# A change to a kernel

A Trainium2 kernel in raw Bass. Each change is traced through the code before it is run; then its result is given, and at the end why.

## The inputs

From the reference program:

~~~python
kernel_name = 'mk_conv_seq_d2_conv_nhwc256_4ca787'
~~~

The reference program's inputs, by name, type and shape:

~~~text
x: float32 [4, 64, 256, 256]
L0_conv_z: float32 [1, 256, 33]
L0_conv_Xw1: float32 [33, 64]
L0_conv_Xb1: float32 [64]
L0_conv_Xw2: float32 [64, 64]
L0_conv_Xb2: float32 [64]
L0_conv_Xw3: float32 [64, 64]
L0_conv_Xb3: float32 [64]
L0_conv_Xwo: float32 [64, 64]
L0_conv_Xfreq: float32 [1, 64]
L0_conv_Yw1: float32 [33, 64]
L0_conv_Yb1: float32 [64]
L0_conv_Yw2: float32 [64, 64]
L0_conv_Yb2: float32 [64]
L0_conv_Yw3: float32 [64, 64]
L0_conv_Yb3: float32 [64]
L0_conv_Ywo: float32 [64, 64]
L0_conv_Yfreq: float32 [1, 64]
L0_conv_bias: float32 [64]
L1_conv_weights: float32 [64, 256, 256]
L1_conv_gamma: float32 [64]
L1_conv_beta: float32 [64]
~~~

## The kernel

This version passes the check below. Parts that the changes do not touch are left out, as marked.

~~~python
import math
from contextlib import ExitStack
import concourse.bass as bass
import numpy as np
from concourse import mybir
F32 = mybir.dt.float32
F32R = mybir.dt.float32r
ALU = mybir.AluOpType
ACT = mybir.ActivationFunctionType
P = 128
BLOCKS = 2
SIDE = P * BLOCKS
# ... lines 13 to 16 left out
COL_ZT, COL_W1 = 0, SIDE
# ... lines 18 to 22 left out
ROUND_MAGIC = 1.5 * 2.0 ** 23
TWO_PI_BELOW = float(np.nextafter(np.float32(2.0 * math.pi), np.float32(0.0)))
WARM_FIRST, WARM_LAYER, WARM_TOEPLITZ = 4, 2, 24
# ... lines 26 to 35 stand in the diff
    def __init__(self, body, place):
        self.body, self.place = body, place
    def static(self):
        return isinstance(self.body, int)
    def number(self, offset=0):
        return self.body * UNROLL + (self.place + offset)
    def channel(self, offset=0):
        return self.body * (UNROLL // 2) + (self.place // 2 + offset)
    def trail(self, lag):
        return Step(self.body, self.place - lag)
    def first_of_channel(self):
        return self.place % 2 == 0
    def half(self):
        return self.place % 2
    def slot(self, n):
        return self.place % n
    def ring(self, n):
        return self.place // 2 % n
    def turns_gone(self, n):
        return self.body * (UNROLL // (2 * n)) + self.place // 2 // n
    def turn(self, n):
        return self.body * (UNROLL // (2 * n)) + (self.place // 2 // n + 1)
def run_steps(engine, pairs, fill, last_lag, stage):
    for s in range(fill):
        stage(Step(s // UNROLL, s % UNROLL))
    with engine.Fori(fill // UNROLL, pairs // UNROLL) as body:
        for place in range(UNROLL):
            stage(Step(body, place))
    for s in range(pairs, pairs + last_lag + 1):
        stage(Step(s // UNROLL, s % UNROLL))
def build(nc, x, xt, wt, params, out):
    CH, IMGS = xt.shape[0], xt.shape[2]
    PAIR = IMGS // 2
    PAIRS = CH * 2
    assert IMGS == 4 and PAIRS % UNROLL == 0
    GROUPS = IMGS * BLOCKS
    XR = 4
    NPARAM = params.shape[1]
    def active(st):
        return not st.static() or 0 <= st.number() < PAIRS
    def starts(st):
        return st.first_of_channel() and active(st)
    def ending(st, count):
        return st.static() and PAIRS - count <= st.number() < PAIRS
    def last_pair(st):
# ... lines 81 to 92 stand in the diff
    def wait_chan(eng, sem, st, offset):
        if not st.static() or st.channel(offset) > 0:
            eng.wait_ge(sem, st.channel(offset))
    with ExitStack() as ctx:
        def sb(name, shape, dt=F32):
            return ctx.enter_context(nc.sbuf_tensor(name, shape, dt))
        def ps(name, shape):
            return ctx.enter_context(nc.psum_tensor(name, shape, F32))
        def sem(name):
            return ctx.enter_context(nc.semaphore(name))
        pad_dram = nc.dram_tensor("filters_padded", [2, CH, PAD], F32, kind="Internal")
        own_dram = nc.dram_tensor("partition_moments", [XR, 2 * P], F32, kind="Internal")
        par = sb("par", [P, NPARAM])
# ... lines 106 to 110 left out
        xt_sb = sb("xt_sb", [P, XR, IMGS, BLOCKS, SIDE])
        x_sb = sb("x_sb", [P, 4, BLOCKS, PAIR, SIDE])
        xh = sb("xh", [P, 4, PAIR, SIDE], F32R)
        xl = sb("xl", [P, 4, PAIR, SIDE], F32R)
        toep_whole = sb("toep_whole", [P, XR, 2, SIDE])
        toep = sb("toep", [P, 2, 2, 2, SIDE], F32R)
        uh = sb("uh", [P, 2, BLOCKS, PAIR, SIDE], F32R)
        ul = sb("ul", [P, 2, BLOCKS, PAIR, SIDE], F32R)
        z_sb = sb("z_sb", [P, XR, 2, BLOCKS, PAIR, SIDE])
        out_sb = sb("out_sb", [P, 4, BLOCKS, PAIR, SIDE])
        zh = sb("zh", [P, 2, BLOCKS, PAIR, SIDE], F32R)
        zl = sb("zl", [P, 2, BLOCKS, PAIR, SIDE], F32R)
        w_sb = sb("w_sb", [P, 2, BLOCKS, SIDE])
        wh = sb("wh", [P, 2, BLOCKS, SIDE], F32R)
        wl = sb("wl", [P, 2, BLOCKS, SIDE], F32R)
# ... lines 126 to 128 left out
        own = sb("own", [P, XR, 2])
        everyone = sb("everyone", [P, 2, 2 * P + 2])
# ... lines 131 to 139 left out
        gain = sb("gain", [P, XR, 1])
        offset = sb("offset", [P, XR, 1])
        shift = sb("shift", [P, XR, GROUPS])
        early = [z_sb[:, i].rearrange("p c k b w -> p (c k b w)") for i in range(XR)]
# ... lines 144 to 153 stand in the diff
        const_ready = sem("const_ready")
        layer_done = sem("layer_done")
        reduced = sem("reduced")
# ... lines 157 to 161 left out
        xt_landed = [sem(f"xt_landed{i}") for i in range(XR)]
        x_landed = [sem(f"x_landed{i}") for i in range(4)]
# ... lines 164 to 171 stand in the diff
        xl_ready = sem("xl_ready")
        wh_ready = sem("wh_ready")
        wl_ready = sem("wl_ready")
        u_done = sem("u_done")
        uh_ready = sem("uh_ready")
        ul_ready = sem("ul_ready")
        y_done = sem("y_done")
        z_ready = sem("z_ready")
        zh_ready = sem("zh_ready")
        zl_ready = sem("zl_ready")
        c_done = sem("c_done")
        c_half_done = sem("c_half_done")
        bn_ready = sem("bn_ready")
        red_ready = sem("red_ready")
        shifted = sem("shifted")
        mean_in = sem("mean_in")
        averaged = sem("averaged")
        neg_mean_ready = sem("neg_mean_ready")
        gathered = sem("gathered")
        spread = [sem(f"spread{i}") for i in range(2)]
# ... lines 192 to 200 left out
        shift_ready = sem("shift_ready")
        norm_done = sem("norm_done")
# ... lines 203 to 205 left out
        stored = [sem(f"stored{i}") for i in range(4)]
# ... lines 207 to 216 left out
        def chan_value(kind, st):
            return par[:, bass.ds(st.channel(COL_CHAN + kind * CH), 1)]
        def z_parts(zs):
            if last_pair(zs):
# ... lines 221 to 227 stand in the diff
            for start, end, landed in ((0, COL_W2, first_landed), (COL_W2, COL_DECAY, weights_landed),
                                       (COL_DECAY, NPARAM, rest_landed)):
                sp.dma_start(par[:, start:end], params[:, start:end]).then_inc(landed, 16)
            def load_xt(m, slot):
                sp.dma_start(xt_sb[:, slot, :, :, :].rearrange("p b k h -> p (b k h)"),
                             xt[m, :, :, :, :].rearrange("p b k h -> p (b k h)"))\
                    .then_inc(xt_landed[slot], 16)
            def load_x(m, h, slot):
                sp.dma_start(x_sb[:, slot, :, :, :].rearrange("p k b w -> p (k b w)"),
                             x[m, :, h, :, :, :].rearrange("p k b w -> p (k b w)"))\
                    .then_inc(x_landed[slot], 16)
            def load_w(m, slot):
                sp.dma_start(w_sb[:, slot, :, :].rearrange("p k w -> p (k w)"),
                             wt[m, :, :, :].rearrange("p k w -> p (k w)"))\
                    .then_inc(w_landed[slot], 16)
# ... lines 243 to 257 left out
            def stage(st):
                done = st.trail(LAG_STORE)
                if active(done):
                    m, h = done.channel(), done.half()
                    normed = z_sb[:, done.ring(XR), h] if ending(done, 4) else out_sb[:, done.slot(4)]
                    if ending(done, 2):
                        for k in range(BLOCKS - h):
                            sp.wait_ge(last_done, BLOCKS * h + k + 1)
# ... lines 266 to 268 left out
                    else:
                        wait(sp, norm_done, done, 1)
                        sp.dma_start(out[m, :, h, :, :, :].rearrange("p k b w -> p (k b w)"),
                                     normed.rearrange("p k b w -> p (k b w)"))\
# ... lines 273 to 279 stand in the diff
                    wait_chan(sp, wl_ready, ws, -1)
                    load_w(ws.channel(), ws.ring(2))
                xs = st.trail(LAG_LOAD_X)
                if active(xs):
                    wait(sp, z_ready, xs, -3)
                    load_x(xs.channel(), xs.half(), xs.slot(4))
                ts = st.trail(LAG_LOAD_XT)
                if starts(ts) and not (ts.static() and ts.channel() < 2):
                    wait(sp, u_done, ts, -2 * XR + 2)
                    load_xt(ts.channel(), ts.ring(XR))
            run_steps(sp, PAIRS, 2 * UNROLL, LAG_STORE, stage)
            for i in range(4):
                sp.wait_ge(stored[i], 16 * (CH // 2 - i // 2))
            sp.wait_ge(last_stored, 16 * 3)
        @block.gpsimd
        def _(pool):
            nc.gpsimd.memset(filt[:, 0:P], 0.0).then_inc(const_ready, 1)
# ... lines 297 to 300 left out
            def shift_means(ms):
                r = ms.ring(XR)
                wait(pool, red_ready, ms, 2)
                wait(pool, bn_ready, ms, 2)
                means = stat[:, r].rearrange("p g (b s) -> p (g b) s", b=PAIR)[:, :, 1]
                nc.gpsimd.tensor_tensor(means, means, red[:, r], ALU.add).then_inc(shifted, 1)
            def inverse_deviation(vs):
                r = vs.ring(XR)
                wait_chan(pool, veps_ready, vs, 1)
                nc.gpsimd.tensor_tensor(rstd[:, r], veps[:, r], minus_half[:, :], ALU.pow).then_inc(rstd_ready, 1)
            def late_gain_and_offset(vs):
                r, m = vs.ring(XR), vs.channel()
                turn = m - (CH - 3) + 1
                pool.wait_ge(rstd_ready, m + 1)
                nc.gpsimd.tensor_tensor(gain[:, r], rstd[:, r], chan_column(1, m), ALU.mult).then_inc(late_gain, 1)
                pool.wait_ge(late_gain, turn)
                pool.wait_ge(neg_mean_ready, m + 1)
                nc.gpsimd.tensor_tensor(offset[:, r], neg_mean[:, r], gain[:, r], ALU.mult).then_inc(late_scaled, 1)
# ... lines 319 to 375 stand in the diff
            inverse_deviation(Step(0, PAIRS - 2))
        @block.scalar
        def _(act):
            act.wait_ge(const_ready, 4)
            nc.scalar.activation(sine_loaded[:, :], minus_half[:, :], ACT.Sin)
            for layer in range(3):
# ... lines 382 to 388 stand in the diff
                    act.wait_ge(reduced, 5 * layer + 4 + 2 * i)
                    nc.scalar.activation(hid[:, half], part[:, half], ACT.Sin, scale=TWO_PI_BELOW)\
                        .then_inc(hid_ready, 1)
            def round_u(us):
                if active(us):
                    wait(act, u_done, us, 1)
# ... lines 395 to 480 stand in the diff
                rows = z_sb[:, r, 1, k, b]
                g = (BLOCKS + k) * PAIR + b
                return nc.scalar.activation(rows, rows, ACT.Identity, bias=shift[:, r, g:g + 1], scale=gain[:, r])
# ... lines 484 to 486 left out
            nc.scalar.dma_start(out[CH - 1, :, 1, 1, :, :].rearrange("p b w -> p (b w)"),
                                z_sb[:, r, 1, 1].rearrange("p b w -> p (b w)")).then_inc(last_stored_act, 16)
            act.wait_ge(last_stored_act, 16)
        @block.tensor
        def _(pe):
            def mm(o, a, b, start, stop):
                return nc.tensor.matmul(o, a, b, start=start, stop=stop)
            def keep_warm(count):
                for _ in range(count):
                    mm(ps_c[:, 0], ones[:, :], ones[:, :].unsqueeze(1).broadcast_to([P, SIDE * PAIR // P, P]), True, True)
            pe.wait_ge(const_ready, 4)
# ... lines 498 to 517 stand in the diff
                for a in range(BLOCKS):
                    for h in range(a + 1):
                        cols = slice(P * (a - h), P * (a - h + 1))
                        t_h, t_l = toep[:, t, 0, 0, cols], toep[:, t, 0, 1, cols]
                        mm(ps_z[:, a], t_h, uh[:, s, h], h == 0, False)
                        mm(ps_z[:, a], t_h, ul[:, s, h], False, False)
                        last = mm(ps_z[:, a], t_l, uh[:, s, h], False, h == a)
                last.then_inc(y_done, 1)
            def product_c(cs, bank, blocks=range(BLOCKS), between=None):
                wait_chan(pe, wl_ready, cs, 1)
                wait(pe, zl_ready, cs, 1)
                w = cs.ring(2)
                high, low = z_parts(cs)
                for a in blocks:
                    for k in range(BLOCKS):
# ... lines 533 to 535 left out
                        last = mm(bank[:, a], w_l, high[:, k], False, k == BLOCKS - 1)
                        if between is not None and k == 0:
                            between(CH - 2)
                if BLOCKS - 1 in blocks:
# ... lines 540 to 584 stand in the diff
                pe.wait_ge(mean_in, m + 1)
                mm(ps_avg[:, 0, 2 * (m % 2):2 * (m % 2) + 2], ones[:, :].bitcast(F32), own[:, m % XR], True, True).then_inc(averaged, 1)
            def average_last():
                pe.wait_ge(mean_in, CH)
# ... lines 589 to 591 left out
                mm(ps_avg[:, 0, 2:4], ones[:, :].bitcast(F32), own[:, (CH - 1) % XR], True, True).then_inc(averaged, 1)
            def average_moment(m):
                pe.wait_ge(moment_in, m - (CH - 2) + 1)
# ... lines 595 to 607 stand in the diff
        def _(dve):
            dve.wait_ge(first_landed, 16)
            nc.vector.tensor_scalar(freq_turns[:, :], par[:, COL_FREQ:COL_FREQ + 1], 1.0 / (2.0 * math.pi),
                                    None, ALU.mult).then_inc(reduced, 1)
            dve.wait_ge(reduced, 1)
            nc.vector.tensor_scalar(bias_turns[:, :], par[:, COL_BIAS:COL_BIAS + 3], freq_turns[:, 0:1],
# ... lines 614 to 620 stand in the diff
                    if i == 0:
                        dve.wait_ge(reduced, 5 * layer + 2)
                    else:
                        dve.wait_ge(second_arg, layer + 1)
                    nc.vector.tensor_scalar(turns[:, half], arg[:, half], ROUND_MAGIC, ROUND_MAGIC,
                                            ALU.add, ALU.subtract).then_inc(reduced, 1)
# ... lines 627 to 629 left out
                    nc.vector.tensor_tensor(part[:, half], arg[:, half], turns[:, half], ALU.subtract)\
                        .then_inc(reduced, 1)
            dve.wait_ge(rest_landed, 16)
# ... lines 633 to 639 stand in the diff
                e, r = vs.ring(2), vs.ring(XR)
                dve.wait_ge(spread[e], vs.turn(2) * 16)
                everyones = everyone[:, e].rearrange("p (n two) -> p two n", two=2)
# ... lines 643 to 645 left out
                wait_chan(dve, mean_stat_ready, vs, 1)
                nc.vector.memset(spacer[:, :], 0.0)
                nc.vector.bn_aggr(mean_var[:, e], mean_stat[:, e]).then_inc(totals_ready, 1)
                wait_chan(dve, totals_ready, vs, 1)
                wait_chan(dve, var_sum_ready, vs, 1)
# ... lines 651 to 654 left out
            def gain_and_offset(vs):
                r = vs.ring(XR)
                wait_chan(dve, neg_mean_ready, vs, 1)
                wait_chan(dve, rstd_ready, vs, 1)
                nc.vector.tensor_scalar(gain[:, r], rstd[:, r], chan_value(1, vs), None, ALU.mult)\
                    .then_inc(gain_ready, 1)
                wait_chan(dve, gain_ready, vs, 1)
                nc.vector.tensor_scalar(offset[:, r], neg_mean[:, r], gain[:, r], chan_value(2, vs),
                                        ALU.mult, ALU.add).then_inc(offset_ready, 1)
            def mean_of_partition(ms):
                r = ms.ring(XR)
                wait_chan(dve, shifted, ms, 1)
                nc.vector.memset(spacer[:, :], 0.0)
                nc.vector.bn_aggr(own[:, r], stat[:, r].rearrange("p g s -> p (g s)"))\
                    .then_inc(mean_in, 1)
            def whole_z(zs):
                r, h = zs.ring(XR), zs.half()
                dve.wait_ge(x_landed[zs.slot(4)], zs.turn(2) * 16)
                wait(dve, norm_done, zs, 1 - 2 * XR)
                wait(dve, y_done, zs, 1)
                nc.vector.scalar_tensor_tensor(
                    out=z_sb[:, r, h].rearrange("p k b w -> p (k b w)"),
                    in0=x_sb[:, zs.slot(4)].rearrange("p k b w -> p (k b w)"),
                    scalar=chan_value(0, zs), in1=ps_z[:, :, :, :].rearrange("p k b w -> p (k b w)"),
                    op0=ALU.mult, op1=ALU.add).then_inc(z_ready, 1)
            def reduce_block(cs, bank, k, b):
                r, h = cs.ring(XR), cs.half()
                g = (h * BLOCKS + k) * PAIR + b
                return nc.vector.tensor_tensor_reduce(
                    products[:, cs.slot(2), k, b], z_sb[:, r, h, k, b], bank[:, k, b],
                    1.0 / math.sqrt(SIDE), 0.0, ALU.mult, ALU.add, red[:, r, g:g + 1])
            def reduce_rows(cs, bank):
                wait(dve, c_done, cs, 1)
                for k in range(BLOCKS):
                    for b in range(PAIR):
                        last = reduce_block(cs, bank, k, b)
                last.then_inc(red_ready, 1)
            def statistics(zs):
                wait(dve, z_ready, zs, 1)
                r, h = zs.ring(XR), zs.half()
                for k in range(BLOCKS):
# ... lines 696 to 729 stand in the diff
            def deviation_of_means(vs):
                r, e = vs.ring(XR), vs.ring(2)
# ... lines 732 to 743 left out
            def whole_variance(vs, count):
                r, e = vs.ring(XR), vs.ring(2)
                dve.wait_ge(averaged, count)
                dve.wait_ge(var_sum_ready, vs.channel(1))
                nc.vector.tensor_scalar(veps[:, r], ps_avg[:, 1, e:e + 1], var_sum[:, e], None, ALU.add)\
                    .then_inc(veps_ready, 1)
            def norm_rows(vs, h, k, b):
                r, g = vs.ring(XR), (h * BLOCKS + k) * PAIR + b
                rows = z_sb[:, r, h, k, b]
                return nc.vector.tensor_scalar(rows, rows, gain[:, r], shift[:, r, g:g + 1], ALU.mult, ALU.add)
# ... lines 754 to 760 stand in the diff
            for k, b in ((0, 0), (0, 1), (1, 0)):
                reduce_block(end[1], ps_c, k, b)
            deviation_of_means(before)
            mean_and_variance(before)
            reduce_block(end[1], ps_c, 1, 1).then_inc(red_ready, 1)
# ... lines 766 to 775 stand in the diff
            dve.wait_ge(red_ready, PAIRS - 1)
            dve.wait_ge(bn_ready, PAIRS)
            means = stat[:, r].rearrange("p g (b s) -> p (g b) s", b=PAIR)[:, :, 1]
# ... lines 779 to 781 left out
            nc.vector.bn_aggr(own[:, r], stat[:, r].rearrange("p g s -> p (g s)")).then_inc(mean_in, 1)
# ... lines 783 to 824 left out
    for col, name in ((COL_W2, "w2"), (COL_W3, "w3"), (COL_WO, "wo")):
# ... lines 826 to 843 left out
~~~

## The check

Each version is built for the chip and then run in the instruction-level simulator with its race detector on. The run must end, and the outputs must be finite and agree with the reference within bounds. A version can fail by a data race, a semaphore race, a deadlock, NaN or inf, wrong values, a read of memory that it has not written, or a refusal by the build. The simulator fills memory that was never written with NaN and refuses most reads of bytes that still belong to an earlier tile.

## Change 1, to the kernel above

~~~diff
--- before.py
+++ after.py
@@ -26,10 +26,9 @@
 UNROLL = 8
 LOAD_AHEAD = 4
 LAG_T = 1
-LAG_W, LAG_U, LAG_Z, LAG_RED = 2, 2, 3, 4
-LAG_MEAN = 6
-LAG_SPREAD, LAG_TOTAL, LAG_POWER, LAG_NORM = 7, 8, 9, 10
-LAG_LOAD_XT, LAG_LOAD_T, LAG_LOAD_W, LAG_LOAD_X = 1, 3, 3, 5
+LAG_W, LAG_U, LAG_Z, LAG_PARTS, LAG_RED = 3, 2, 3, 4, 5
+LAG_MEAN, LAG_GATHER, LAG_SPREAD, LAG_TOTAL, LAG_NORM = 6, 7, 8, 10, 11
+LAG_LOAD_XT, LAG_LOAD_T, LAG_LOAD_W, LAG_LOAD_X = 1, 2, 5, 5
 LAG_STORE = LOAD_AHEAD + LAG_NORM + 1
 END_STEPS = 1
 class Step:
@@ -81,12 +80,8 @@
         return st.static() and st.number() == PAIRS - 1
     def first_channel(st):
         return st.static() and st.channel() == 0
-    def toeplitz_step(st):
-        if st.static() and 2 <= st.number() <= 3:
-            return st.trail(0 if st.number() == 2 else LAG_T + 1)
-        return st.trail(LAG_T)
-    def second_pair(st):
-        return st.static() and st.number() == 1
+    def late(st):
+        return st.static() and st.number() >= PAIRS
     def wait(eng, sem, st, offset):
         if not st.static() or st.number(offset) > 0:
             eng.wait_ge(sem, st.number(offset))
@@ -144,10 +139,10 @@
         filt = early[2][:, 0:PAD]
         arg, turns, part, hid = (early[3][:, i * SIDE:(i + 1) * SIDE] for i in range(4))
         HALVES = [slice(P * i, P * (i + 1)) for i in range(2)]
-        ps_u = ps("ps_u", [P, BLOCKS, PAIR, SIDE])
+        ps_u = ps("ps_u", [P, 2, BLOCKS, PAIR, SIDE])
         ps_z = ps("ps_z", [P, BLOCKS, PAIR, SIDE])
         ps_c = ps("ps_c", [P, BLOCKS, PAIR, SIDE])
-        ps_avg = ps("ps_avg", [P, 2, SIDE * PAIR])
+        ps_avg = ps_u[:, 1].rearrange("p k b w -> p k (b w)")
         first_landed = sem("first_landed")
         weights_landed = sem("weights_landed")
         rest_landed = sem("rest_landed")
@@ -164,8 +159,8 @@
         t_landed = [sem(f"t_landed{i}") for i in range(XR)]
         w_landed = [sem(f"w_landed{i}") for i in range(2)]
         first_s_landed = sem("first_s_landed")
-        first_sh_ready = sem("first_sh_ready")
-        first_sl_ready = sem("first_sl_ready")
+        th_right_ready = sem("th_right_ready")
+        tl_right_ready = sem("tl_right_ready")
         th_ready = sem("th_ready")
         tl_ready = sem("tl_ready")
         xh_ready = sem("xh_ready")
@@ -221,7 +216,7 @@
                 return uh[:, 0], ul[:, 0]
             return zh[:, zs.slot(2)], zl[:, zs.slot(2)]
         def u_bank(us):
-            return ps_c if second_pair(us) else ps_u
+            return ps_u[:, us.slot(2)]
         block = ctx.enter_context(nc.Block())
         @block.sync
         def _(sp):
@@ -273,7 +268,7 @@
                             .then_inc(stored[done.slot(4)], 16)
                 ts = st.trail(LAG_LOAD_T)
                 if starts(ts) and not first_channel(ts):
-                    wait(sp, u_done, ts, -2 * XR + 2)
+                    wait(sp, y_done, ts, -2 * XR + 1)
                     load_toeplitz(ts.channel(), ts.ring(XR))
                 ws = st.trail(LAG_LOAD_W)
                 if starts(ws) and not (ws.static() and ws.channel() < 1):
@@ -319,57 +314,65 @@
                 pool.wait_ge(late_scaled, turn)
                 nc.gpsimd.tensor_tensor(offset[:, r], offset[:, r], chan_column(2, m), ALU.add)\
                     .then_inc(late_offset, 1)
-            def stage(st):
-                ms = st.trail(LAG_MEAN)
-                if starts(ms) and not ending(ms, 4):
-                    shift_means(ms)
-                def low_toeplitz(ts, parts):
-                    t = ts.ring(2)
-                    wait_chan(pool, th_ready, ts, 1)
-                    nc.gpsimd.tensor_tensor(toep[:, t, parts, 1], toep_whole[:, ts.ring(XR), parts],
-                                            toep[:, t, parts, 0].bitcast(F32), ALU.subtract)\
-                        .then_inc(tl_ready, 1)
-                ts = toeplitz_step(st)
-                if starts(ts):
-                    if first_channel(ts):
-                        pool.wait_ge(first_sh_ready, 1)
-                        nc.gpsimd.tensor_tensor(toep[:, 0, 1, 1], toep_whole[:, 0, 1],
-                                                toep[:, 0, 1, 0].bitcast(F32), ALU.subtract)\
-                            .then_inc(first_sl_ready, 1)
-                    elif ts.static() and ts.channel() == 1:
-                        pass
-                    else:
-                        low_toeplitz(ts, slice(0, 2))
-                if active(st):
-                    wait(pool, xh_ready, st, 1)
-                    r, h = st.ring(XR), st.half()
-                    nc.gpsimd.tensor_tensor(xl[:, st.slot(4)], xt_sb[:, r, PAIR * h:PAIR * (h + 1), 0],
-                                            xh[:, st.slot(4)].bitcast(F32), ALU.subtract)\
-                        .then_inc(xl_ready, 1)
-                if starts(ts) and first_channel(ts):
-                    low_toeplitz(ts, slice(0, 1))
-                elif starts(ts) and ts.static() and ts.channel() == 1:
-                    low_toeplitz(ts, slice(0, 2))
-                ws = st.trail(LAG_W)
-                if starts(ws):
-                    r = ws.ring(2)
-                    wait_chan(pool, wh_ready, ws, 1)
-                    nc.gpsimd.tensor_tensor(wl[:, r], w_sb[:, r], wh[:, r].bitcast(F32),
-                                            ALU.subtract).then_inc(wl_ready, 1)
-                vs = st.trail(LAG_POWER)
-                if starts(vs) and not ending(vs, 6):
-                    inverse_deviation(vs)
+            def low_toeplitz(ts, part, high, low):
+                t = ts.ring(2)
+                wait_chan(pool, high, ts, 1)
+                nc.gpsimd.tensor_tensor(toep[:, t, part, 1], toep_whole[:, ts.ring(XR), part],
+                                        toep[:, t, part, 0].bitcast(F32), ALU.subtract).then_inc(low, 1)
+            def low_x(xs):
+                wait(pool, xh_ready, xs, 1)
+                r, h = xs.ring(XR), xs.half()
+                nc.gpsimd.tensor_tensor(xl[:, xs.slot(4)], xt_sb[:, r, PAIR * h:PAIR * (h + 1), 0],
+                                        xh[:, xs.slot(4)].bitcast(F32), ALU.subtract).then_inc(xl_ready, 1)
+            def low_z(zs):
+                wait(pool, zh_ready, zs, 1)
+                r, h = zs.ring(XR), zs.half()
+                high, low = z_parts(zs)
+                nc.gpsimd.tensor_tensor(low, z_sb[:, r, h], high.bitcast(F32), ALU.subtract)\
+                    .then_inc(zl_ready, 1)
+            def low_w(ws):
+                r = ws.ring(2)
+                wait_chan(pool, wh_ready, ws, 1)
+                nc.gpsimd.tensor_tensor(wl[:, r], w_sb[:, r], wh[:, r].bitcast(F32),
+                                        ALU.subtract).then_inc(wl_ready, 1)
+            def late_stage(st):
+                if st.number() == PAIRS:
+                    low_z(Step(0, PAIRS - 4))
+                    shift_means(Step(0, PAIRS - 6))
+                    inverse_deviation(Step(0, PAIRS - 10))
+                elif st.number() == PAIRS + 1:
+                    inverse_deviation(Step(0, PAIRS - 8))
                 zs = st.trail(LAG_Z)
                 if last_pair(zs):
                     inverse_deviation(Step(0, PAIRS - 6))
                     late_gain_and_offset(Step(0, PAIRS - 6))
                 if active(zs):
-                    wait(pool, zh_ready, zs, 1)
-                    r, h = zs.ring(XR), zs.half()
-                    high, low = z_parts(zs)
-                    nc.gpsimd.tensor_tensor(low, z_sb[:, r, h], high.bitcast(F32), ALU.subtract)\
-                        .then_inc(zl_ready, 1)
-            run_steps(pool, PAIRS, 2 * UNROLL, LAG_MEAN - 3, stage)
+                    low_z(zs)
+            def stage(st):
+                if late(st):
+                    late_stage(st)
+                    return
+                zs = st.trail(LAG_PARTS)
+                if active(zs):
+                    low_z(zs)
+                if st.first_of_channel():
+                    low_x(st)
+                    if first_channel(st):
+                        low_x(st.trail(-1))
+                    low_toeplitz(st, 1, th_right_ready, tl_right_ready)
+                    if not first_channel(st):
+                        low_x(st.trail(-1))
+                    ms, vs = st.trail(LAG_MEAN), st.trail(LAG_TOTAL)
+                    if active(ms):
+                        shift_means(ms)
+                    if active(vs):
+                        inverse_deviation(vs)
+                else:
+                    low_toeplitz(st.trail(LAG_T), 0, th_ready, tl_ready)
+                    ws = st.trail(LAG_W)
+                    if active(ws):
+                        low_w(ws)
+            run_steps(pool, PAIRS, 2 * UNROLL, 3, stage)
             shift_means(Step(0, PAIRS - 4))
             inverse_deviation(Step(0, PAIRS - 4))
             late_gain_and_offset(Step(0, PAIRS - 4))
@@ -382,7 +385,7 @@
                 act.wait_ge(layer_done, 2 * layer + 2)
                 if layer == 0:
                     act.wait_ge(bias_turns_ready, 1)
-                nc.scalar.activation(arg[:, HALVES[1]], ps_u[:, 1, 0, 0:P], ACT.Identity,
+                nc.scalar.activation(arg[:, HALVES[1]], ps_u[:, 0, 1, 0, 0:P], ACT.Identity,
                                      bias=bias_turns[:, layer:layer + 1], scale=freq_turns[:, 0:1])\
                     .then_inc(second_arg, 1)
                 for i, half in enumerate(HALVES):
@@ -395,86 +398,122 @@
                     wait(act, y_done, us, -1)
                     nc.scalar.activation(uh[:, us.slot(2)], u_bank(us)[:, :, :, :], ACT.Copy)\
                         .then_inc(uh_ready, 1)
-            def stage(st):
-                filling = st.static() and st.number() <= 4
-                if filling:
-                    round_u(st.trail(LAG_U))
-                def high_toeplitz(ts):
-                    r = ts.ring(XR)
-                    parts = slice(0, 2)
-                    if first_channel(ts):
-                        parts = slice(0, 1)
-                        act.wait_ge(first_s_landed, 16)
-                        nc.scalar.activation(toep[:, 0, 1, 0], toep_whole[:, 0, 1], ACT.Copy)\
-                            .then_inc(first_sh_ready, 1)
+            def high_x(xs):
+                r, h = xs.ring(XR), xs.half()
+                if h == 0:
+                    act.wait_ge(xt_landed[r], xs.turn(XR) * 16)
+                wait(act, u_done, xs, -3)
+                nc.scalar.activation(xh[:, xs.slot(4)], xt_sb[:, r, PAIR * h:PAIR * (h + 1), 0],
+                                     ACT.Copy).then_inc(xh_ready, 1)
+            def high_right_toeplitz(ts):
+                r = ts.ring(XR)
+                if first_channel(ts):
+                    act.wait_ge(first_s_landed, 16)
+                else:
                     act.wait_ge(t_landed[r], ts.turn(XR) * 16)
-                    wait(act, y_done, ts, -2)
-                    nc.scalar.activation(toep[:, ts.ring(2), parts, 0], toep_whole[:, r, parts], ACT.Copy)\
-                        .then_inc(th_ready, 1)
-                ts = toeplitz_step(st)
-                if active(st):
-                    r, h = st.ring(XR), st.half()
-                    if h == 0:
-                        act.wait_ge(xt_landed[r], st.turn(XR) * 16)
-                    wait(act, u_done, st, -3)
-                    nc.scalar.activation(xh[:, st.slot(4)], xt_sb[:, r, PAIR * h:PAIR * (h + 1), 0],
-                                         ACT.Copy).then_inc(xh_ready, 1)
-                if starts(ts):
-                    high_toeplitz(ts)
-                ws = st.trail(LAG_W)
-                if starts(ws):
-                    r = ws.ring(2)
-                    act.wait_ge(w_landed[r], ws.turn(2) * 16)
-                    wait(act, c_done, ws, -2)
-                    nc.scalar.activation(wh[:, r], w_sb[:, r], ACT.Copy).then_inc(wh_ready, 1)
-                if not filling:
-                    round_u(st.trail(LAG_U))
-                no = st.trail(LAG_NORM)
-                if starts(no) and not ending(no, 2):
-                    r = no.ring(XR)
+                wait(act, u_done, ts, -2)
+                nc.scalar.activation(toep[:, ts.ring(2), 1, 0], toep_whole[:, r, 1], ACT.Copy)\
+                    .then_inc(th_right_ready, 1)
+            def high_left_toeplitz(ts):
+                r = ts.ring(XR)
+                act.wait_ge(t_landed[r], ts.turn(XR) * 16)
+                wait(act, y_done, ts, -2)
+                nc.scalar.activation(toep[:, ts.ring(2), 0, 0], toep_whole[:, r, 0], ACT.Copy)\
+                    .then_inc(th_ready, 1)
+            def high_w(ws):
+                r = ws.ring(2)
+                act.wait_ge(w_landed[r], ws.turn(2) * 16)
+                wait(act, c_done, ws, -2)
+                nc.scalar.activation(wh[:, r], w_sb[:, r], ACT.Copy).then_inc(wh_ready, 1)
+            def high_z(zs):
+                wait(act, z_ready, zs, 1)
+                if last_pair(zs):
+                    wait(act, y_done, zs, 0)
+                else:
+                    wait(act, c_done, zs, -1)
+                r, h = zs.ring(XR), zs.half()
+                nc.scalar.activation(z_parts(zs)[0], z_sb[:, r, h], ACT.Copy).then_inc(zh_ready, 1)
+            def gather_means(ms):
+                r = ms.ring(XR)
+                wait_chan(act, mean_in, ms, 1)
+                nc.scalar.dma_start(own_dram[r:r + 1, :].rearrange("o (p n) -> (o p) n", n=2), own[:, r])\
+                    .then_inc(gathered, 16)
+            def spread_means(ss):
+                act.wait_ge(gathered, ss.channel(1) * 16)
+                nc.scalar.dma_start(everyone[:, ss.ring(2), 0:2 * P],
+                                    bass.AP(own_dram, ss.ring(XR) * 2 * P, [[0, P], [1, 2 * P]]))\
+                    .then_inc(spread[ss.ring(2)], 16)
+            def norm(no):
+                r, h = no.ring(XR), no.half()
+                if no.first_of_channel():
                     if ending(no, 6):
                         act.wait_ge(late_offset, no.channel() - (CH - 3) + 1)
                     else:
                         wait_chan(act, offset_ready, no, 1)
                     nc.scalar.activation(shift[:, r], red[:, r], ACT.Identity, bias=offset[:, r],
                                          scale=gain[:, r]).then_inc(shift_ready, 1)
+                    wait_chan(act, shift_ready, no, 1)
+                to = out_sb[:, no.slot(4)]
+                if ending(no, 4):
+                    to = z_sb[:, r, h]
+                elif not no.static() or no.channel() > 1:
+                    act.wait_ge(stored[no.slot(4)], no.turns_gone(2) * 16)
+                for k in range(BLOCKS):
+                    for b in range(PAIR):
+                        g = (h * BLOCKS + k) * PAIR + b
+                        last = nc.scalar.activation(to[:, k, b], z_sb[:, r, h, k, b], ACT.Identity,
+                                                    bias=shift[:, r, g:g + 1], scale=gain[:, r])
+                last.then_inc(norm_done, 1)
+            def late_stage(st):
+                if st.number() == PAIRS:
+                    high_z(Step(0, PAIRS - 4))
+                    norm(Step(0, PAIRS - 11))
+                    spread_means(Step(0, PAIRS - 8))
+                round_u(st.trail(LAG_U))
+                no = st.trail(LAG_NORM - 1)
                 if active(no) and not ending(no, 2):
-                    if no.first_of_channel():
-                        wait_chan(act, shift_ready, no, 1)
-                    r, h = no.ring(XR), no.half()
-                    to = out_sb[:, no.slot(4)]
-                    if ending(no, 4):
-                        to = z_sb[:, r, h]
-                    elif not no.static() or no.channel() > 1:
-                        act.wait_ge(stored[no.slot(4)], no.turns_gone(2) * 16)
-                    for k in range(BLOCKS):
-                        for b in range(PAIR):
-                            g = (h * BLOCKS + k) * PAIR + b
-                            last = nc.scalar.activation(to[:, k, b], z_sb[:, r, h, k, b], ACT.Identity,
-                                                        bias=shift[:, r, g:g + 1], scale=gain[:, r])
-                    last.then_inc(norm_done, 1)
-                ms = st.trail(LAG_MEAN)
-                if starts(ms) and not ending(ms, 4):
-                    r = ms.ring(XR)
-                    wait_chan(act, mean_in, ms, 1)
-                    nc.scalar.dma_start(own_dram[r:r + 1, :].rearrange("o (p n) -> (o p) n", n=2), own[:, r])\
-                        .then_inc(gathered, 16)
-                ss = st.trail(LAG_SPREAD)
-                if starts(ss) and not ending(ss, 4):
-                    act.wait_ge(gathered, ss.channel(1) * 16)
-                    nc.scalar.dma_start(everyone[:, ss.ring(2), 0:2 * P],
-                                        bass.AP(own_dram, ss.ring(XR) * 2 * P, [[0, P], [1, 2 * P]]))\
-                        .then_inc(spread[ss.ring(2)], 16)
+                    norm(no)
+                if st.number() == PAIRS:
+                    gather_means(Step(0, PAIRS - 6))
+                elif st.number() == PAIRS + 1:
+                    spread_means(Step(0, PAIRS - 6))
                 zs = st.trail(LAG_Z)
                 if active(zs):
-                    wait(act, z_ready, zs, 1)
-                    if last_pair(zs):
-                        wait(act, y_done, zs, 0)
-                    else:
-                        wait(act, c_done, zs, -1)
-                    r, h = zs.ring(XR), zs.half()
-                    nc.scalar.activation(z_parts(zs)[0], z_sb[:, r, h], ACT.Copy).then_inc(zh_ready, 1)
-            run_steps(act, PAIRS, 2 * UNROLL, LAG_NORM, stage)
+                    high_z(zs)
+            def stage(st):
+                if late(st):
+                    late_stage(st)
+                    return
+                zs, no = st.trail(LAG_PARTS), st.trail(LAG_NORM)
+                if st.first_of_channel():
+                    if active(zs):
+                        high_z(zs)
+                    round_u(st.trail(LAG_U))
+                    high_x(st)
+                    if first_channel(st):
+                        high_x(st.trail(-1))
+                    high_right_toeplitz(st)
+                    if not first_channel(st):
+                        high_x(st.trail(-1))
+                    if active(no):
+                        norm(no)
+                    ss = st.trail(LAG_SPREAD)
+                    if active(ss):
+                        spread_means(ss)
+                else:
+                    round_u(st.trail(LAG_U))
+                    if active(zs):
+                        high_z(zs)
+                    ms = st.trail(LAG_GATHER)
+                    if active(ms):
+                        gather_means(ms)
+                    if active(no):
+                        norm(no)
+                    high_left_toeplitz(st.trail(LAG_T))
+                    ws = st.trail(LAG_W)
+                    if active(ws):
+                        high_w(ws)
+            run_steps(act, PAIRS, 2 * UNROLL, LAG_NORM - 1, stage)
             act.wait_ge(last_shift, 1)
             r = (CH - 1) % XR
             def norm_last(k, b):
@@ -498,20 +537,20 @@
             keep_warm(WARM_FIRST)
             pe.wait_ge(first_landed, 16)
             for i, half in enumerate(HALVES):
-                mm(ps_u[:, i, 0, 0:P], par[:, COL_W1:COL_W1 + P],
+                mm(ps_u[:, 0, i, 0, 0:P], par[:, COL_W1:COL_W1 + P],
                    par[:, COL_ZT + half.start:COL_ZT + half.stop], True, True).then_inc(layer_done, 1)
             pe.wait_ge(weights_landed, 16)
             for layer, col in enumerate((COL_W2, COL_W3, COL_WO)):
                 keep_warm(WARM_LAYER)
                 for i, half in enumerate(HALVES):
                     pe.wait_ge(hid_ready, 2 * layer + 1 + i)
-                    mm(ps_u[:, i, 0, 0:P], par[:, col:col + P], hid[:, half], True, True)\
+                    mm(ps_u[:, 0, i, 0, 0:P], par[:, col:col + P], hid[:, half], True, True)\
                         .then_inc(layer_done, 1)
             pe.wait_ge(filt_ready, 2)
             keep_warm(WARM_TOEPLITZ)
             def product_y(zs):
-                if first_channel(zs):
-                    pe.wait_ge(tl_ready, 1)
+                if zs.first_of_channel():
+                    wait_chan(pe, tl_ready, zs, 1)
                 wait(pe, ul_ready, zs, 1)
                 wait(pe, z_ready, zs, 0)
                 s, t = zs.slot(2), zs.ring(2)
@@ -540,45 +579,54 @@
                     last.then_inc(c_done, 1)
                 else:
                     last.then_inc(c_half_done, 1)
+            def product_u(us):
+                r, t = us.ring(XR), us.ring(2)
+                first = first_channel(us) and us.first_of_channel()
+                if first:
+                    pe.wait_ge(th_right_ready, 1)
+                elif us.first_of_channel() or first_channel(us):
+                    wait_chan(pe, tl_right_ready, us, 1)
+                wait(pe, xl_ready, us, 1)
+                wait(pe, ul_ready, us, -1)
+                s = us.slot(4)
+                places = [(h, b, slice(P * h, P * (h + 1))) for h in range(BLOCKS) for b in range(PAIR)]
+                for h, b, rows in places:
+                    o = u_bank(us)[:, h, b, :]
+                    mm(o, xh[:, s, b, rows], toep[:, t, 1, 0, :], b == 0 or not first, False)
+                    if not first:
+                        mm(o, xh[:, s, b, rows], toep[:, t, 1, 1, :], False, False)
+                    mm(o, xl[:, s, b, rows], toep[:, t, 1, 0, :], False, False)
+                    last = mm(o[:, P:SIDE], xt_sb[:, r, PAIR * us.half() + b, 1, rows],
+                              toep_whole[:, r, 1, 0:P], False, not first)
+                if first:
+                    pe.wait_ge(tl_right_ready, 1)
+                    for h, b, rows in places:
+                        last = mm(u_bank(us)[:, h, b, :], xh[:, s, b, rows], toep[:, t, 1, 1, :], False,
+                                  b == PAIR - 1)
+                last.then_inc(u_done, 1)
+            def late_stage(st):
+                if st.number() == PAIRS:
+                    wait(pe, red_ready, Step(0, PAIRS - 5), 0)
+                    product_c(Step(0, PAIRS - 5), ps_c)
+                product_u(st.trail(LAG_U))
+                product_y(st.trail(LAG_Z))
+                wait(pe, red_ready, Step(0, PAIRS - 4), 0)
+                product_c(Step(0, PAIRS - 4), ps_c, [st.number() - PAIRS])
             def stage(st):
-                us = st.trail(LAG_U)
-                if active(us):
-                    r, t = us.ring(XR), us.ring(2)
-                    first = first_channel(us) and not second_pair(us)
-                    if first:
-                        pe.wait_ge(first_sh_ready, 1)
-                    elif us.first_of_channel():
-                        wait_chan(pe, tl_ready, us, 1)
-                    wait(pe, xl_ready, us, 1)
-                    if not second_pair(us):
-                        wait(pe, ul_ready, us, 0)
-                    s = us.slot(4)
-                    places = [(h, b, slice(P * h, P * (h + 1))) for h in range(BLOCKS) for b in range(PAIR)]
-                    for h, b, rows in places:
-                        o = u_bank(us)[:, h, b, :]
-                        mm(o, xh[:, s, b, rows], toep[:, t, 1, 0, :], b == 0 or not first, False)
-                        if not first:
-                            mm(o, xh[:, s, b, rows], toep[:, t, 1, 1, :], False, False)
-                        mm(o, xl[:, s, b, rows], toep[:, t, 1, 0, :], False, False)
-                        last = mm(o[:, P:SIDE], xt_sb[:, r, PAIR * us.half() + b, 1, rows],
-                                  toep_whole[:, r, 1, 0:P], False, not first)
-                    if first:
-                        pe.wait_ge(first_sl_ready, 1)
-                        for h, b, rows in places:
-                            last = mm(u_bank(us)[:, h, b, :], xh[:, s, b, rows], toep[:, t, 1, 1, :], False,
-                                      b == PAIR - 1)
-                    last.then_inc(u_done, 1)
+                if late(st):
+                    late_stage(st)
+                    return
+                if st.first_of_channel():
+                    for us in (st.trail(LAG_U), st.trail(LAG_U - 1)):
+                        if active(us):
+                            product_u(us)
+                cs = st.trail(LAG_RED)
+                if active(cs):
+                    wait(pe, red_ready, cs, 0)
+                    product_c(cs, ps_c)
                 zs = st.trail(LAG_Z)
                 if active(zs):
                     product_y(zs)
-                cs = st.trail(LAG_RED)
-                if st.static() and st.number() >= PAIRS:
-                    late = Step(0, PAIRS - 4)
-                    wait(pe, red_ready, late, 0)
-                    product_c(late, ps_c, [st.number() - PAIRS])
-                elif active(cs):
-                    wait(pe, red_ready, cs, 0)
-                    product_c(cs, ps_c)
             run_steps(pe, PAIRS, UNROLL, END_STEPS, stage)
             end = [Step(0, i) for i in range(PAIRS - 3, PAIRS)]
             def average_first(m):
@@ -595,13 +643,13 @@
                 mm(ps_avg[:, 1, m % 2:m % 2 + 1], ones[:, :].bitcast(F32), last_moment[:, m % 2], True, True)\
                     .then_inc(averaged, 1)
             product_y(end[2])
-            product_c(end[0], ps_u)
+            product_c(end[0], ps_u[:, 0])
             pe.wait_ge(red_ready, PAIRS - 3)
             product_c(end[1], ps_c)
             pe.wait_ge(red_ready, PAIRS - 2)
-            product_c(end[2], ps_u, [0], average_first)
+            product_c(end[2], ps_u[:, 0], [0], average_first)
             average_moment(CH - 2)
-            product_c(end[2], ps_u, [1])
+            product_c(end[2], ps_u[:, 0], [1])
             average_last()
             average_moment(CH - 1)
         @block.vector
@@ -614,7 +662,7 @@
                                     None, ALU.mult).then_inc(bias_turns_ready, 1)
             for layer in range(3):
                 dve.wait_ge(layer_done, 2 * layer + 1)
-                nc.vector.tensor_scalar(arg[:, HALVES[0]], ps_u[:, 0, 0, 0:P],
+                nc.vector.tensor_scalar(arg[:, HALVES[0]], ps_u[:, 0, 0, 0, 0:P],
                                         par[:, COL_BIAS + layer:COL_BIAS + layer + 1],
                                         freq_turns[:, 0:1], ALU.add, ALU.mult).then_inc(reduced, 1)
                 for i, half in enumerate(HALVES):
@@ -633,7 +681,7 @@
             dve.wait_ge(const_ready, 4)
             for i in range(2):
                 dve.wait_ge(layer_done, 7 + i)
-                nc.vector.tensor_tensor(filt[:, P + P * i:P + P * (i + 1)], ps_u[:, i, 0, 0:P],
+                nc.vector.tensor_tensor(filt[:, P + P * i:P + P * (i + 1)], ps_u[:, 0, i, 0, 0:P],
                                         par[:, COL_DECAY + P * i:COL_DECAY + P * (i + 1)], ALU.mult)\
                     .then_inc(filt_ready, 1)
             def totals(vs):
@@ -696,34 +744,49 @@
                     last = nc.vector.bn_stats(stat[:, r, h * BLOCKS + k],
                                               z_sb[:, r, h, k].rearrange("p b w -> p w b"))
                 last.then_inc(bn_ready, 1)
+            def low_u(us):
+                wait(dve, uh_ready, us, 1)
+                nc.vector.tensor_tensor(ul[:, us.slot(2)], u_bank(us)[:, :, :, :],
+                                        uh[:, us.slot(2)].bitcast(F32), ALU.subtract).then_inc(ul_ready, 1)
+            def late_stage(st):
+                if st.number() == PAIRS:
+                    reduce_rows(Step(0, PAIRS - 5), ps_c)
+                    totals(Step(0, PAIRS - 10))
+                    gain_and_offset(Step(0, PAIRS - 10))
+                low_u(st.trail(LAG_U))
+                if st.number() == PAIRS:
+                    mean_of_partition(Step(0, PAIRS - 6))
+                    whole_z(st.trail(LAG_Z))
+                    statistics(Step(0, PAIRS - 4))
+                    statistics(Step(0, PAIRS - 3))
+                else:
+                    totals(Step(0, PAIRS - 8))
+                    whole_z(st.trail(LAG_Z))
+                    gain_and_offset(Step(0, PAIRS - 8))
+                    reduce_rows(Step(0, PAIRS - 4), ps_c)
             def stage(st):
-                gs = st.trail(LAG_NORM)
-                if starts(gs):
-                    gain_and_offset(gs)
+                if late(st):
+                    late_stage(st)
+                    return
+                us, cs, zs, bs = (st.trail(lag) for lag in (LAG_U, LAG_RED, LAG_Z, LAG_PARTS))
+                if active(us):
+                    low_u(us)
+                if st.first_of_channel() and active(bs):
+                    statistics(bs)
+                if active(cs):
+                    reduce_rows(cs, ps_c)
+                vs = st.trail(LAG_TOTAL)
+                if starts(vs):
+                    totals(vs)
+                if active(zs):
+                    whole_z(zs)
+                if starts(vs):
+                    gain_and_offset(vs)
                 ms = st.trail(LAG_MEAN)
                 if starts(ms):
                     mean_of_partition(ms)
-                us = st.trail(LAG_U)
-                if active(us):
-                    wait(dve, uh_ready, us, 1)
-                    nc.vector.tensor_tensor(ul[:, us.slot(2)], u_bank(us)[:, :, :, :],
-                                            uh[:, us.slot(2)].bitcast(F32), ALU.subtract)\
-                        .then_inc(ul_ready, 1)
-                zs = st.trail(LAG_Z)
-                if active(zs):
-                    whole_z(zs)
-                cs = st.trail(LAG_RED)
-                if st.static() and st.number() >= PAIRS:
-                    if st.number() == PAIRS + 1:
-                        gain_and_offset(Step(0, PAIRS - 8))
-                        reduce_rows(Step(0, PAIRS - 4), ps_c)
-                elif active(cs):
-                    reduce_rows(cs, ps_c)
-                if active(zs) and not ending(zs, 2):
-                    statistics(zs)
-                vs = st.trail(LAG_TOTAL)
-                if starts(vs):
-                    totals(vs)
+                if not st.first_of_channel() and active(bs):
+                    statistics(bs)
             run_steps(dve, PAIRS, 2 * UNROLL, END_STEPS, stage)
             end = [Step(0, i) for i in range(PAIRS - 3, PAIRS)]
             before, final = Step(0, PAIRS - 4), Step(0, PAIRS - 2)
@@ -754,7 +817,7 @@
             totals(Step(0, PAIRS - 6))
             whole_z(end[2])
             statistics(end[1])
-            reduce_rows(end[0], ps_u)
+            reduce_rows(end[0], ps_u[:, 0])
             statistics(end[2])
             mean_of_partition(before)
             wait(dve, c_done, end[1], 1)
@@ -766,10 +829,10 @@
             whole_variance(before, 2)
             dve.wait_ge(c_half_done, 2)
             for b in range(PAIR):
-                reduce_block(end[2], ps_u, 0, b)
+                reduce_block(end[2], ps_u[:, 0], 0, b)
             wait(dve, c_done, end[2], 1)
             for b in range(PAIR):
-                last = reduce_block(end[2], ps_u, 1, b)
+                last = reduce_block(end[2], ps_u[:, 0], 1, b)
             last.then_inc(last_red, 1)
             r = final.ring(XR)
             dve.wait_ge(last_red, 1)
~~~

### Trace

**Step 1. Hunks in order.**
- Lags: `LAG_W` 2→3, `LAG_RED` 4→5, new `LAG_PARTS` 4 and `LAG_GATHER` 7, spread 8, total 10, norm 11, load lags changed.
- Helpers: `toeplitz_step` and `second_pair` go, `late` arrives.
- PSUM: `ps_u` gains a slot dimension; `ps_avg` becomes a view of `ps_u[:, 1]`.
- Semaphores: `first_sh_ready`/`first_sl_ready` become `th_right_ready`/`tl_right_ready`.
- `u_bank` picks `us.slot(2)`.
- SP: `load_toeplitz` waits on `y_done` instead of `u_done`.
- Pool, ACT, PE, DVE: bodies reordered into `stage` and `late_stage`; ACT's last lag is 10, Pool's 3.
- Preamble and ending: `ps_u[:, 0, ...]` and `ps_u[:, 0]` operands.

**Step 2. PSUM space.** `ps_u` holds 2·2·2·256·4 = 8192 bytes per partition, 4 banks; `ps_z` and `ps_c` 4096 each, 2 banks each. That is 8 banks, 16 KiB, exactly the size the Trainium skill's PSUM page gives. Each `ps_avg[:, i]` is one 2 KiB bank. It fits.

**Step 3. Is a `ps_u` slot overwritten too early?** At even st, PE runs u(st-2) and u(st-1). `wait(pe, ul_ready, us, -1)` requires ul of us-2, and `low_u` itself waits on `uh_ready`, so both readers have finished. At st=8: u(6) needs `ul_ready` 5, u(7) needs 6; DVE stage 7 supplied ul(5). Closed, with no cycle.

**Step 4. xh and toep reuse.** `high_x` waits `u_done` ≥ xs-3, which covers pair xs-4 of the same slot. The right half waits `u_done` ≥ ts-2 (pair ts-3, the last user of this ring-2 slot). The left half waits `y_done` ≥ ts-2. `product_y` reads only part 0 and `product_u` only part 1, so each wait covers its readers.

**Step 5. toep_whole reload.** `wait(sp, y_done, ts, -2 * XR + 1)` means y(ts-8) is complete. On PE, u(ts-8) and u(ts-7) are issued at stage ts-6 and y(ts-8) at ts-5. The Trainium skill's TensorE page says matmuls complete in program order. The ACT and Pool reads precede `tl_ready` and `tl_right_ready`, which PE waited on. Ordered.

**Step 6. Steady stage, even st.** ACT: z(st-4) high, round_u(st-2), x, right toep, x, norm(st-11), spread(st-8). DVE: low_u(st-2), statistics(st-4), reduce(st-5), totals(st-10), whole_z(st-3), gain(st-10), mean(st-6).
- `whole_z` needs norm(st-11), which ACT reaches without any DVE result later than low_u of earlier stages.
- `gain_and_offset` needs Pool's inverse(st-10), behind shift_means(st-6), which needs red(st-5) (earlier on DVE) and bn(st-5) (DVE at st-1).

No cycle appears.

**Step 7. Can spread overwrite `everyone[e]` while totals reads it?** Spread of pair p+4 is issued at ACT stage p+12. ACT waited on `offset_ready` for p at stage p+11, after totals(p). Gather of the next channel comes a stage after the spread wait, so `gathered` cannot be filled by a later DMA. Both close.

**Step 8. First trips.** ACT stage 0: x(0), x(1), then right toep; Pool follows the same order. PE at st=2 takes u(0) with `th_right_ready` ≥ 1 and later `tl_right_ready` ≥ 1; u(1) waits the latter. Left toep of channel 0 comes at stage 1, and y(0) at st=3 waits `tl_ready` 1. W of channel 0 comes at stage 3: `ws = st.trail(LAG_W)`, 3-3=0. c(0) at st=5 needs `wl_ready` 1. Fine.

**Step 9. Last trips; N = PAIRS, even.** After st=N-1: u through N-3, y through N-4, c through N-6, statistics through N-5, left and right toep through pair N-2. Late N on PE: c(N-5), u(N-2), y(N-3), half of c(N-4). Late N+1: u(N-1), y(N-2), the other half. DVE late stages supply reduce(N-5), totals(N-10), totals(N-8), and their gains. Pool supplies low_z(N-4), shift_means(N-6), inverses of N-10 and N-8. These pair up.

**Step 10. Does W also finish?** The high and low halves are produced only in the odd branch of `stage`: `ws = st.trail(LAG_W)`, `if active(ws): high_w(ws)`, and likewise `low_w(ws)` on Pool. With LAG_W = 3:
- st=1: ws=-2, inactive.
- st=3: pair 0, channel 0.
- st=5: pair 2, channel 1.
- st=N-1: pair N-4, channel CH-2.

Channel CH-1 is pair N-2 and would need st=N+1. There `late(st)` is true (`st.number() >= PAIRS`), so `late_stage(st)` runs and returns. Pool's `late_stage` contains low_z, shift_means, inverse_deviation and late_gain_and_offset; no `low_w`. ACT's contains high_z, norm, spread, round_u, gather; no `high_w`. The old code reached W at st=N through `LAG_W` 2 with `starts(ws)`, pair N-2.

**Step 11. Might another printed line supply it?** After `run_steps(pool, PAIRS, 2 * UNROLL, 3, stage)` Pool has `shift_means(Step(0, PAIRS - 4))`, two inverses and one gain; none touches `wl`. `wl_ready` is incremented only in `low_w`, so it ends at CH-1. The old code needed no W in the unprinted ACT lines 484 to 486.

**Step 12. Who waits for the missing value?** In the PE ending, `product_c(end[1], ps_c)` has `cs = Step(0, PAIRS - 2)`; `wait_chan(pe, wl_ready, cs, 1)` asks for channel (N-2)/2 + 1 = CH. The counter stays at CH-1. PE stops, `c_done` never reaches N-1, DVE stops at `wait(dve, c_done, end[1], 1)`, and the final stores behind `last_done` never start. SP's waits then never pass either. The earlier `product_c(end[0], ps_u[:, 0])`, pair N-3, asks only for CH-1 and passes.

**Step 13. Remaining places before the stop.** `product_c(end[0], ps_u[:, 0])` reuses u(N-2)'s banks; y(N-2) on PE waited on its ul. `ps_avg` is first written after y(N-1), which waited on ul(N-1). Neither races.

**Step 14. Weighing.** No race was found ahead of the ending, and shapes and banks are legal. The missing W split for channel CH-1 is certain on every schedule. The forecast is a hang with PE waiting on `wl_ready`.

Verdict before the run: it deadlocks (chance of passing: 3 in 100).

### Result

The version deadlocked.

~~~text
DeadlockException: Deadlock detected!
simulate(): machine quiescent with 30 timeline(s) still parked — deadlock:
  core 0 I-1254: parked on SemWait { wait: SyncWait { sync_type: semaphore, id: 175, ant_name: Some("late_offset"), wait_mode: sem_ge_imm, wait_value: Some(2), wait_reg: None }, receive_overhead_ns: 8 }
  core 0 I-2059: parked on SemWait { wait: SyncWait { sync_type: semaphore, id: 133, ant_name: Some("wl_ready"), wait_mode: sem_ge_imm, wait_value: Some(64), wait_reg: None }, receive_overhead_ns: 12 }
  core 0 I-2793: parked on SemWait { wait: SyncWait { sync_type: semaphore, id: 141, ant_name: Some("c_done"), wait_mode: sem_ge_imm, wait_value: Some(127), wait_reg: None }, receive_overhead_ns: 7 }
[cut]
~~~

## Trying a fix

Steps 10 to 12 found this. The message's `wl_ready` wait for 64 is `product_c(end[1], ps_c)` asking for CH, and `c_done` 127 is DVE behind it, so PAIRS is 128. `late_offset` 2 waits further downstream. The list is cut. Both late stages must split channel CH-1.

~~~diff
--- before.py
+++ after.py
@@ -343,4 +343,5 @@
                 elif st.number() == PAIRS + 1:
                     inverse_deviation(Step(0, PAIRS - 8))
+                    low_w(Step(0, PAIRS - 2))
                 zs = st.trail(LAG_Z)
                 if last_pair(zs):
@@ -478,4 +479,5 @@
                 elif st.number() == PAIRS + 1:
                     spread_means(Step(0, PAIRS - 6))
+                    high_w(Step(0, PAIRS - 2))
                 zs = st.trail(LAG_Z)
                 if active(zs):
~~~

`high_w` waits for `c_done` PAIRS-4, which the first late product on PE supplies, and SP may load the last W once `wl_ready` is CH-2. Pool's `low_w` follows the inverse that DVE needs and precedes only `low_z(PAIRS-2)`, so no wait closes a ring. `wl_ready` then reaches CH. The remaining risk is a race in the ending that the hang hid, around `ps_avg` inside `ps_u` or in left-out lines; the printed waits appear to order it. Chance of passing: 84 in 100.

The patched version passed the check.

The run confirms that both added W calls let the program end with agreeing outputs; no chip ran it. The patch cures the fault and gives up no part of the change. Neither hunk was tested alone. The forecast's "precedes only `low_z(PAIRS-2)`" is false: the trip at PAIRS + 2 and the calls after `run_steps` follow `low_w` on Pool too, for example `inverse_deviation(Step(0, PAIRS - 6))`.

## Why change 1 failed

The deciding rule comes from the code: a wait for a count above every increment that the program issues cannot end. The Trainium skill's "Debugging Trainium Hangs" lists unsatisfiable semaphore waits as a cause of hangs. Before the change, `stage` had no early return, so the W calls behind `starts(ws)` ran in the drain trips as well. A chip would hang too; not run.

The trace in hindsight. Step 10 decided it by running W at the trips 1, 3, 5 and N-1 and then into `late_stage`; steps 11 and 12 followed the missing increment to the waits on PE and DVE. One clause of step 6 is false, without effect on the verdict: before `norm(st-11)` ACT runs `high_z` of pair st-4, whose `wait(act, z_ready, zs, 1)` needs `whole_z` of DVE stage st-1, which that stage issues after its `low_u`. That result comes from an earlier stage, so it makes no cycle. Step 11 partly rested on left-out ACT lines, and step 12's remark on the final stores on unprinted increments of `last_done`. The patched version's pass settles that supplying the W split alone lets the run end, and the simulator saw no fault in the reuse of banks and slots examined in steps 3 to 5, 7 and 13.

To carry over. When a software-pipelined kernel gets a larger lag and a separate drain routine that returns early, list for each helper the last index it handles before the drain and check that every remaining index is called there or in the ending, or is replaced by other code. Compare the semaphore's final count with the largest wait in the ending.
